# A change to a kernel

A Trainium2 kernel in raw Bass. Each change is traced through the code before it is run; then its result is given, and at the end why.

## The inputs

From the reference program:

~~~python
kernel_name = 'mk_conv_preact_d2_conv_nchw64_r2_66e8d2'
~~~

The reference program's inputs, by name, type and shape:

~~~text
x: float32 [16, 32, 64, 64]
L0_conv_w: float32 [32, 32, 3, 3]
L0_conv_b: float32 [32]
L0_conv_w_child: float32 [32, 32, 3, 3]
L0_conv_b_child: float32 [32]
L0_conv_gate: float32 [1]
L1_conv_dictionary: float32 [512, 256]
~~~

## The kernel

This version passes the check below. Parts that the changes do not touch are left out, as marked.

~~~python
import numpy as np
import concourse.bass as bass
import concourse.mybir as mybir
from contextlib import ExitStack
F32 = mybir.dt.float32
BF16 = mybir.dt.bfloat16
U32 = mybir.dt.uint32
ALU = mybir.AluOpType
ACT = mybir.ActivationFunctionType
AX = mybir.AxisListType
def build_program(nc, x_in, w_in, b_in, wc_in, bc_in, gate_in, dict_in, out):
    IMAGES, C, H, W = x_in.shape
    P = 128
    ATOM_DIM, ATOMS = dict_in.shape
    PATCH = 4
    GR = H // PATCH
    PIX = GR * W
    PAD_W = W + 2
    STEPS = 5
    IMG_R = 4
    ROUNDS = IMAGES // IMG_R
    TILES = 4
    CHUNKS = ATOMS // P
    TAPS = 9
    HALF = PIX // 2
    GN_EPS = 1e-5
    DIAG_EPS = 1e-5
    SCALE_EPS = 1e-5
    NORM_EPS = 1e-10
    JUNK = 6
    ctx = ExitStack()
    with ctx:
        def sb(name, shape, dt=F32):
            return ctx.enter_context(nc.sbuf_tensor(name, shape, dt))
        def sem(name):
            return ctx.enter_context(nc.semaphore(name))
        gram_dram = nc.dram_tensor("gram", [ATOMS, ATOMS], F32, kind="Internal").ap()
# ... lines 38 to 40 left out
        center = sb("center", [P, P])
        iota = sb("iota", [P, ATOMS])
        rank = sb("rank", [P, 8])
        w_taps = sb("w_taps", [P, 3, P])
        w_mid = sb("w_mid", [P, IMG_R, P])
        w_sum = sb("w_sum", [P, 2])
        w_scale = sb("w_scale", [P, 4])
        gate = sb("gate", [P, 2])
        b_raw = sb("b_raw", [P, 2])
        b_eff = sb("b_eff", [P, 1])
        d_sb = sb("d_sb", [P, PATCH, ATOMS])
        d_t = sb("d_t", [P, CHUNKS, PATCH, P])
        xa = sb("xa", [P, IMG_R, GR + 1, PAD_W])
        sum_x = sb("sum_x", [P, 2, IMG_R])
        sum_1 = sb("sum_1", [P, 3, IMG_R])
        gn = sb("gn", [P, 2, 12, IMG_R])
        xb = sb("xb", [P, 2, GR, PAD_W])
        x1 = sb("x1", [P, IMAGES, PIX])
# ... lines 59 to 89 left out
        w_raw = spare[:, 0, 0:2 * C * TAPS].rearrange("p (i n) -> p i n", i=2)
# ... lines 91 to 98 left out
        h = [ctx.enter_context(nc.psum_tensor(f"h{s}", [P, TILES, ATOMS], F32)) for s in range(2)]
        conv_ps = ctx.enter_context(nc.psum_tensor("conv_ps", [P, 2, HALF], F32))
        back_ps = [ctx.enter_context(nc.psum_tensor(f"back_ps{b}", [P, 2, 2 * P], F32)) for b in range(2)]
        const_done = sem("const_done")
        w_loaded = sem("w_loaded")
        d_loaded = sem("d_loaded")
        pads_zero = sem("pads_zero")
        w_sum_ready = sem("w_sum_ready")
# ... lines 107 to 119 left out
        xa_loaded = [sem(f"xa_loaded{m}") for m in range(IMG_R)]
        xb_loaded = [sem(f"xb_loaded{m}") for m in range(2)]
        x_stats = sem("x_stats")
        x_stats_ps = sem("x_stats_ps")
        x_var = sem("x_var")
        x_root = sem("x_root")
        x_params = sem("x_params")
        x_normed = sem("x_normed")
        w_mid_ready = sem("w_mid_ready")
# ... lines 129 to 131 left out
        y_stats_ps = sem("y_stats_ps")
        y_var = sem("y_var")
        y_root = sem("y_root")
        y_params = sem("y_params")
# ... lines 136 to 149 left out
        y_stored = sem("y_stored")
        dve_step = sem("dve_step")
# ... lines 152 to 154 left out
        held = {eng: sem(f"held_{name}") for name, eng in (('pool', nc.gpsimd), ('pe', nc.tensor), ('act', nc.scalar), ('dve', nc.vector))}
        def hold(eng, signal, value):
            eng.wait_ge(signal, value)
            eng.sem_inc(held[eng], 1)
        @block.sync
        def _(sp):
            for i, (w_d, b_d) in enumerate([(w_in, b_in), (wc_in, bc_in)]):
                for q in range(PATCH):
                    part = slice(q * C, (q + 1) * C)
                    sp.dma_start(w_raw[part, i, :], w_d.rearrange("o i a b -> o (i a b)")).then_inc(w_loaded, 16)
                    sp.dma_start(b_raw[part, i:i + 1], b_d.rearrange("(o i) -> o i", i=1)).then_inc(w_loaded, 16)
            sp.dma_start(gate[:, 0:1], gate_in.rearrange("(a b) -> a b", a=1).to_broadcast([P, 1])).then_inc(w_loaded, 16)
            def source(n):
                return x_in[n] if isinstance(n, int) else x_in[bass.ds(n, 1)].rearrange("a c r w -> (a c) r w")
            def load_a(n, m):
                src = source(n)
                for q in range(PATCH - 1):
                    sp.dma_start(xa[q * C:(q + 1) * C, m, 0:GR, 1:W + 1], src[:, q:H:PATCH, :]).then_inc(xa_loaded[m], 16)
                sp.dma_start(xa[3 * C:4 * C, m, 1:GR + 1, 1:W + 1], src[:, PATCH - 1:H:PATCH, :]).then_inc(xa_loaded[m], 16)
            def load_b(n, m):
                src = source(n)
                for q in range(PATCH - 1):
                    sp.dma_start(xb[q * C:(q + 1) * C, m % 2, 0:GR, 1:W + 1], src[:, q + 1:H:PATCH, :]).then_inc(xb_loaded[m % 2], 16)
                sp.dma_start(xb[3 * C:4 * C, m % 2, 0:GR - 1, 1:W + 1], src[:, PATCH:H:PATCH, :]).then_inc(xb_loaded[m % 2], 16)
            sp.wait_ge(pads_zero, 1)
            load_a(0, 0)
            load_a(1, 1)
            d_view = dict_in.rearrange("(c r x) a -> r c (x a)", r=PATCH, x=PATCH)
            for q in range(PATCH):
                sp.dma_start(d_sb[q * C:(q + 1) * C, :, :].rearrange("p x a -> p (x a)"), d_view[q]).then_inc(d_loaded, 16)
            load_a(2, 2)
            load_a(3, 3)
            load_b(0, 0)
            load_b(1, 1)
            sp.wait_ge(gram_sb_done, 1)
            sp.dma_start(gram_dram.rearrange("(k p) a -> p k a", p=P), gram[:, :, :]).then_inc(gram_stored, 16)
            def loads_ahead(f, more=True):
                for m in range(IMG_R):
                    n = IMG_R * f + m
                    if more or m + 2 < IMG_R:
                        sp.wait_ge(conv_done, 2 * n + 2)
                        load_b(n + 2, m)
                    if more:
                        load_a(n + IMG_R, m)
            def store(r, m):
                n = IMG_R * r + m
                sp.wait_ge(y_done, 2 * n + 4)
                dst = out[n] if isinstance(n, int) else out[bass.ds(n, 1)].rearrange("a c r w -> (a c) r w")
                for q in range(PATCH):
                    part = slice(q * C, (q + 1) * C)
                    src = x1[part, n, :] if isinstance(n, int) else x1[part, bass.ds(n, 1), :].rearrange("p a n -> p (a n)")
                    sp.dma_start(dst[:, q:H:PATCH, :], src.rearrange("p (g w) -> p g w", w=W)).then_inc(y_stored, 16)
            def body(r, front, more, behind):
                if behind:
                    store(r - 1, 0)
                if front:
                    loads_ahead(r + 1, more)
                if behind:
                    for m in range(1, IMG_R):
                        store(r - 1, m)
# ... lines 215 to 219 left out
            body(ROUNDS - 1, False, False, True)
            for m in range(IMG_R):
                store(ROUNDS - 1, m)
            sp.wait_ge(y_stored, 16 * PATCH * IMAGES)
        @block.gpsimd
        def _(pool):
            n = 0
            def step(ins):
                nonlocal n
                n += 1
                ins.then_inc(pool_step, 1)
                pool.wait_ge(pool_step, n)
            step(nc.gpsimd.memset(ident[:, :], 0.0))
            step(nc.gpsimd.memset(same_channel[:, :], 0.0))
            step(nc.gpsimd.memset(center[:, :], 0.0))
            step(nc.gpsimd.memset(ones[:, :], 1.0))
            step(nc.gpsimd.iota(iota_i[:, :], pattern=[[1, ATOMS]], base=0, channel_multiplier=0))
            def put_ones(t, offset):
                step(nc.gpsimd.affine_select(out=t, in_=t, compare_op=ALU.not_equal, fill=1.0,
                                             base=-offset, pattern=[[1, t.shape[1]]], channel_multiplier=-1))
            put_ones(ident[:, :], 0)
            for q in range(1 - PATCH, PATCH):
                put_ones(same_channel[:, :], q * C)
            put_ones(center[:, 0:P // 2], 0)
            put_ones(center[:, P // 2:P], -C)
            nc.gpsimd.tensor_copy(iota[:, :], iota_i[:, :]).then_inc(const_done, 1)
            def gather(r, s, k):
                hold(pool, idx_ready[s], (STEPS - 1) * r + k + 1)
                for t in range(TILES):
                    pool.indirect_dma_start(out=rows[s][:, k, t, :], out_offset=None, in_=gram_dram[:, :],
                                            in_offset=bass.IndirectOffsetOnAxis(ap=idx_u[s][:, k, t:t + 1], axis=0)
                                            ).then_inc(rows_in[s][k], 16)
            pool.wait_ge(gram_stored, 16)
            pool_base = n
            def sum_picked(r, m):
                for t in range(2):
                    hold(pool, picked_ready, 2 * (IMG_R * r + m) + t + 1)
                    for j in range(1, STEPS):
                        last = nc.gpsimd.tensor_tensor(picked[:, m % 2, t, 0, :], picked[:, m % 2, t, 0, :],
                                                       picked[:, m % 2, t, j, :], ALU.add)
                        if j < STEPS - 1:
                            count = pool_base + 2 * (STEPS - 2) * (IMG_R * r + m) + (STEPS - 2) * t + j
                            last.then_inc(pool_step, 1)
                            hold(pool, pool_step, count)
                    last.then_inc(coef_ready, 1)
            def body(r, behind):
                for k in range(STEPS - 1):
                    for s in range(2):
                        gather(r, s, k)
                        if behind and (s, k) == (0, 2):
                            sum_picked(r - 1, 2)
                if behind:
                    sum_picked(r - 1, 3)
                sum_picked(r, 0)
                sum_picked(r, 1)
            body(0, False)
            with pool.Fori(1, ROUNDS) as r:
                body(r, True)
            sum_picked(ROUNDS - 1, 2)
            sum_picked(ROUNDS - 1, 3)
        @block.tensor
        def _(pe):
            def mm(dst, lhs, rhs, start, stop, skip=False):
                return nc.tensor.matmul(dst, lhs, rhs, start=start, stop=stop, skip_group_check=skip)
            pe.sem_inc(coef_t_ps, 2)
# ... lines 285 to 288 left out
            for c in range(PATCH):
                last = mm(conv_ps[:, 1, 0:ATOMS], ones[:, :], d_tmp[:, c, :], c == 0, c == PATCH - 1)
            last.then_inc(d_sq_ps, 1)
            def x_sums(f):
                pe.wait_ge(x_stats, 2 * IMG_R * (f + 1))
                mm(conv_ps[:, 0, 0:2 * IMG_R], same_channel[:, :], sum_x[:, :, :].rearrange("p a m -> p (a m)"),
                   True, True).then_inc(x_stats_ps, 1)
            pe.wait_ge(w_ready, 1)
            x_sums(0)
# ... lines 298 to 307 left out
            def y_sums(f):
                pe.wait_ge(y_stats, IMG_R * (f + 1))
                mm(conv_ps[:, 0, 0:3 * IMG_R], same_channel[:, :], sum_1[:, :, :].rearrange("p a m -> p (a m)"),
                   True, True).then_inc(y_stats_ps, 1)
# ... lines 312 to 325 left out
            def correlate(f, s):
                pe.wait_ge(z_done, IMG_R * f + 2 * s + 2)
                if not (isinstance(f, int) and f == 0):
                    pe.wait_ge(h_read[s], STEPS * f)
                for t in range(TILES):
                    zt = z[:, 2 * s + t // 2, t % 2 * HALF:(t % 2 + 1) * HALF].rearrange("p (n c) -> p c n", c=PATCH)
                    for c in range(PATCH):
                        last = mm(h[s][:, t, :], zt[:, c, :], d_sb[:, c, :], t % 2 == 0 and c == 0, c == PATCH - 1, True)
                    if t % 2:
                        last.then_inc(h_ready[s], 1)
            def update(r, s, k):
                pe.wait_ge(rows_in[s][k], 16 * TILES * (r + 1))
                for t in range(TILES):
                    pe.wait_ge(diag_ready[s], TILES * (r * (STEPS - 1) + k) + t + 1)
                    for j in range(k + 1):
                        last = mm(h[s][:, t, :], diag[s][:, t, j, :], rows[s][:, j, t, :], False, j == k, True)
                    if t % 2:
                        last.then_inc(h_ready[s], 1)
            def coef_transposes(r, m):
                n = IMG_R * r + m
                pe.wait_ge(coef_ready, 2 * n + 2)
                pe.wait_ge(y_done, 2 * n + 2)
                for k in range(CHUNKS):
                    for t in range(2):
                        last = nc.tensor.transpose(back_ps[0][:, k, t * P:(t + 1) * P],
                                                   picked[:, m % 2, t, 0, k * P:(k + 1) * P], ident[:, :])
                last.then_inc(coef_t_ps, 1)
            def reconstruct(r, m):
                n = IMG_R * r + m
                pe.wait_ge(coef_t_done, n + 1)
                for half in (1, 0):
                    for c2 in range(2):
                        c = 2 * half + c2
                        if isinstance(n, int):
                            res = x1[:, n, c:PIX:PATCH]
                        else:
                            res = x1[:, bass.ds(n, 1), c:PIX:PATCH].rearrange("p a n -> p (a n)")
                        mm(back_ps[half][:, c2, :], ident[:, :], res, c2 == 0, False, True)
                        for k in range(CHUNKS):
                            last = mm(back_ps[half][:, c2, :], d_t[:, k, c, :], coef_t[:, k, :], False,
                                      k == CHUNKS - 1, True)
                    last.then_inc(recon_ps, 1)
            for m in range(IMG_R):
                conv(0, m)
# ... lines 370 to 372 left out
            correlate(0, 0)
            def body(r, front, behind):
                f = r + 1
                b = r - 1
                correlate(r, 1)
                if front:
                    x_sums(f)
                if behind:
                    coef_transposes(b, 0)
                    reconstruct(b, 0)
                update(r, 0, 0)
                if behind:
                    coef_transposes(b, 1)
                update(r, 1, 0)
                if front:
                    conv(f, 0)
                update(r, 0, 1)
                if front:
                    conv(f, 1)
                update(r, 1, 1)
                if front:
                    conv(f, 2)
                if behind:
                    reconstruct(b, 1)
                update(r, 0, 2)
                if front:
                    conv(f, 3)
                update(r, 1, 2)
                if front:
                    y_sums(f)
                update(r, 0, 3)
                if behind:
                    coef_transposes(b, 2)
                    reconstruct(b, 2)
                update(r, 1, 3)
                if behind:
                    coef_transposes(b, 3)
                    reconstruct(b, 3)
                if front:
                    correlate(f, 0)
# ... lines 413 to 418 left out
                reconstruct(ROUNDS - 1, m)
        @block.scalar
        def _(act):
            act.wait_ge(w_loaded, 16 * (4 * PATCH + 1))
            nc.scalar.activation(gate[:, 1:2], gate[:, 0:1], ACT.Sigmoid).then_inc(gate_done, 1)
            def x_statistics(f, m):
                hold(act, xa_loaded[m], 16 * PATCH * (f + 1))
                for i, func in enumerate((ACT.Copy, ACT.Square)):
                    n = 2 * m + i
                    if n >= 3:
                        hold(act, x_stats, 2 * IMG_R * f + n - 2)
                    nc.scalar.activation(unread[:, n % 3], xa[:, m, :, 1:W + 1], func,
                                         accum_out=sum_x[:, i, m:m + 1]).then_inc(x_stats, 1)
            def root(ready, done, which, f):
                act.wait_ge(ready, f + 1)
                nc.scalar.activation(gn[:, which, 5, :], gn[:, which, 4, :], ACT.Sqrt).then_inc(done, 1)
            def norm_x(f, m):
                if m == 0:
                    act.wait_ge(x_params, f + 1)
                act.wait_ge(xb_loaded[m % 2], 16 * PATCH * (2 * f + m // 2 + 1))
                bias, scale = gn[:, 0, 9, m:m + 1], gn[:, 0, 8, m:m + 1]
                inner = slice(0, (PATCH - 1) * C)
                for part in (xa[:, m, 1:GR], xa[inner, m, 0:1], xb[:, m % 2, 0:GR - 1], xb[inner, m % 2, GR - 1:GR]):
                    n_part = part.shape[0]
                    last = nc.scalar.activation(part[:, :, 1:W + 1], part[:, :, 1:W + 1], ACT.Identity,
                                                bias=bias[0:n_part], scale=scale[0:n_part])
                last.then_inc(x_normed, 1)
            def image_of(t, n):
                return t[:, n, :] if isinstance(n, int) else t[:, bass.ds(n, 1), :].rearrange("p a n -> p (a n)")
            def out_conv(f, m):
                n = IMG_R * f + m
                hold(act, conv_done, 2 * n + 2)
                for b in range(2):
                    nc.scalar.activation(image_of(x1, n)[:, b * HALF:(b + 1) * HALF], conv_ps[:, b, :], ACT.Identity,
                                         bias=gn[:, 0, 10, m:m + 1], accum_out=sum_1[:, b, m:m + 1]).then_inc(x1_done, 1)
                hold(act, x1_done, 2 * n + 2)
                nc.scalar.activation(z[:, m, :], image_of(x1, n), ACT.Square, accum_out=sum_1[:, 2, m:m + 1]
                                     ).then_inc(y_stats, 1)
            def norm_y(f, m):
                n = IMG_R * f + m
                if m == 0:
                    hold(act, y_params, f + 1)
                nc.scalar.activation(z[:, m, :], image_of(x1, n), ACT.Identity,
                                     bias=gn[:, 1, 9, m:m + 1], scale=gn[:, 1, 8, m:m + 1]).then_inc(z_done, 1)
            def scores(r, s, k):
                for b in range(2):
                    act.wait_ge(h_ready[s], 2 * (STEPS * r + k) + b + 1)
                    if b == 0 and not (isinstance(r, int) and r == 0 and k == 0):
                        act.wait_ge(h_read[s], STEPS * r + k)
                    nc.scalar.activation(score[s][:, 2 * b:2 * b + 2, :], h[s][:, 2 * b:2 * b + 2, :], ACT.Abs
                                         ).then_inc(score_ready[s], 1)
            def diags(r, s, k):
                act.wait_ge(dx_ready[s], (STEPS - 1) * r + k + 1)
                if not (isinstance(r, int) and r == 0 and k == 0):
                    act.wait_ge(h_ready[s], 2 * (STEPS * r + k) + 2)
                for t in range(TILES):
                    for j in range(k + 1):
                        last = nc.scalar.activation(diag[s][:, t, j, :], ident[:, :], ACT.Copy, scale=dx[s][:, t, j:j + 1])
                    last.then_inc(diag_ready[s], 1)
            def copy_coef(r, m):
                n = IMG_R * r + m
                act.wait_ge(coef_t_ps, n + 3)
                nc.scalar.activation(coef_t[:, :, :], back_ps[0][:, :, :], ACT.Copy, scale=-1.0).then_inc(coef_t_done, 1)
            def out_back(r, m):
                n = IMG_R * r + m
                dst = image_of(x1, n).rearrange("p (n c) -> p c n", c=PATCH)
                for q, half in enumerate((1, 0)):
                    hold(act, recon_ps, 2 * n + q + 1)
                    nc.scalar.activation(dst[:, 2 * half:2 * half + 2, :], back_ps[half][:, :, :], ACT.Copy).then_inc(y_done, 1)
            act.sem_inc(y_done, 2)
            x_statistics(0, 0)
            x_statistics(0, 1)
            act.wait_ge(d_loaded, 16 * PATCH)
            nc.scalar.activation(d_tmp[:, :, :], d_sb[:, :, :], ACT.Square).then_inc(d_sq, 1)
            x_statistics(0, 2)
            x_statistics(0, 3)
            act.wait_ge(d_nrm, 1)
            nc.scalar.activation(d_norm[:, 1, :], d_norm[:, 0, :], ACT.Sqrt).then_inc(d_root, 1)
            root(x_var, x_root, 0, 0)
            act.wait_ge(d_t_ps, 1)
            for k in range(CHUNKS):
                last = nc.scalar.activation(d_t[:, k, :, :].rearrange("p c n -> p (c n)"),
                                            back_ps[k][:, :, :].rearrange("p a n -> p (a n)"), ACT.Copy)
            last.then_inc(d_t_done, 1)
            norm_x(0, 0)
            norm_x(0, 1)
# ... lines 505 to 512 left out
            def body(r, front, behind):
# ... lines 514 to 520 left out
                    root(x_var, x_root, 0, f)
                if behind:
                    copy_coef(b, 0)
                if front:
                    norm_x(f, 0)
                if behind:
                    out_back(b, 0)
                diags(r, 0, 0)
                scores(r, 0, 1)
                if behind:
                    copy_coef(b, 1)
                if front:
# ... lines 533 to 587 left out
        def _(dve):
            v = nc.vector
            n = 0
            def step(ins):
                nonlocal n
                n += 1
                ins.then_inc(dve_step, 1)
                return n
            def after(count):
                dve.wait_ge(dve_step, count)
            def sync():
                after(n)
            def restart():
                nonlocal n
                sync()
                dve.sem_clear(dve_step)
                n = 0
# ... lines 605 to 607 left out
            sync()
            for m in range(IMG_R):
                step(v.memset(xa[3 * C:4 * C, m, 0, :], 0.0))
                step(v.memset(xa[:, m, GR, :], 0.0))
            for m in range(2):
                step(v.memset(xb[3 * C:4 * C, m, GR - 1, :], 0.0))
            sync()
# ... lines 615 to 622 left out
                for k in range(STEPS):
                    step(v.memset(n_inv[s][:, :, k, k:k + 1], 1.0))
            step(v.memset(w_taps[:, :, :], 0.0))
            def variance(f, which, sums, done):
                g = gn[:, which]
                dve.wait_ge(sums, f + 1)
                first = 1 - which
                c = step(v.tensor_scalar(g[:, first:3, :].rearrange("p a m -> p (a m)"),
                                         conv_ps[:, 0, 0:(3 - first) * IMG_R], 1.0 / (H * W), None, ALU.mult))
                if which:
                    after(c)
                    c = step(v.tensor_tensor(g[:, 1, :], g[:, 0, :], g[:, 1, :], ALU.add))
                after(c)
                c = step(v.tensor_tensor(g[:, 3, :], g[:, 1, :], g[:, 1, :], ALU.mult))
                after(c)
                c = step(v.tensor_tensor(g[:, 3, :], g[:, 2, :], g[:, 3, :], ALU.subtract))
                after(c)
                v.tensor_scalar(g[:, 4, :], g[:, 3, :], 0.0, GN_EPS, ALU.max, ALU.add).then_inc(done, 1)
            def norm_params(f, which, root_done, done):
                g = gn[:, which]
                dve.wait_ge(root_done, f + 1)
                step(v.reciprocal(g[:, 6, :], g[:, 5, :]))
                sync()
                step(v.tensor_tensor(g[:, 6, :], g[:, 6, :], g[:, 4, :], ALU.mult))
                sync()
                step(v.tensor_tensor(g[:, 7, :], g[:, 5, :], g[:, 6, :], ALU.add))
                sync()
                step(v.tensor_scalar(g[:, 7, :], g[:, 7, :], 0.5, None, ALU.mult))
                sync()
                step(v.reciprocal(g[:, 8, :], g[:, 7, :]))
                step(v.tensor_scalar(g[:, 10, :], g[:, 1, :], b_eff[:, 0:1], None, ALU.add))
                sync()
                v.scalar_tensor_tensor(out=g[:, 9, :], in0=g[:, 1, :], scalar=-1.0, in1=g[:, 8, :],
                                       op0=ALU.mult, op1=ALU.mult).then_inc(done, 1)
            def middle_weights(f):
                for m in range(IMG_R):
                    c = step(v.scalar_tensor_tensor(out=w_mid[:, m, :], in0=center[:, :], scalar=gn[:, 0, 7, m:m + 1],
                                                    in1=w_taps[:, 1, :], op0=ALU.mult, op1=ALU.add))
                after(c)
                dve.sem_inc(w_mid_ready, 1)
            def scan(r, s, k, other=iter(())):
                first = []
                for t in range(TILES):
                    if t % 2 == 0:
                        hold(dve, score_ready[s], 2 * (STEPS * r + k) + t // 2 + 1)
                    first.append(step(v.max(out=top[s][:, t, :], in_=score[s][:, t, :])))
                    next(other, None)
                for t in range(TILES):
                    after(first[t])
                    step(v.max_index(out=top_i[s][:, t, :], in_max=top[s][:, t, :], in_values=score[s][:, t, :]))
                    next(other, None)
                    next(other, None)
                for _ in other:
                    pass
            def select(r, s, k, other=iter(())):
                sync()
                if k == 0:
                    step(v.memset(x_neg[s][:, :, 1:STEPS], 0.0))
                    step(v.tensor_copy(idx_u[s][:, 0, :], top_i[s][:, :, 0]))
                    c = step(v.tensor_copy(idx[s][:, :, 0], top_i[s][:, :, 0]))
                else:
                    by_rank = rank[:, :].rearrange("p (a c) -> p a c", a=1).to_broadcast([P, TILES, 8])
                    if k == 1:
                        step(v.tensor_tensor(keep[s][:, :, :], top_i[s][:, :, :],
                                             idx[s][:, :, 0:1].to_broadcast([P, TILES, 8]), ALU.not_equal))
                        c = step(v.tensor_tensor(enc[s][:, :, :], top_i[s][:, :, :], by_rank, ALU.add))
                        next(other, None)
                    else:
                        i8 = top_i[s][:, :, :].rearrange("p t (c a) -> p t c a", a=1).to_broadcast([P, TILES, 8, k])
                        old = idx[s][:, :, 0:k].rearrange("p t (a j) -> p t a j", a=1).to_broadcast([P, TILES, 8, k])
                        c = step(v.tensor_tensor(free[s][:, :, :, 0:k], i8, old, ALU.not_equal))
                        step(v.tensor_tensor(enc[s][:, :, :], top_i[s][:, :, :], by_rank, ALU.add))
                        after(c)
                        c = step(v.tensor_reduce(keep[s][:, :, :], free[s][:, :, :, 0:k], AX.X, ALU.min))
                        next(other, None)
                    after(c)
                    c = step(v.tensor_tensor(enc[s][:, :, :], enc[s][:, :, :], keep[s][:, :, :], ALU.mult))
                    next(other, None)
                    after(c)
                    c = step(v.tensor_reduce(best[s][:, :], enc[s][:, :, :], AX.X, ALU.max))
                    next(other, None)
                    after(c)
                    c = step(v.tensor_scalar(idx_u[s][:, k, :], best[s][:, :], 1023, None, ALU.bitwise_and))
                    next(other, None)
                    after(c)
                    c = step(v.tensor_copy(idx[s][:, :, k], idx_u[s][:, k, :]))
                    next(other, None)
                after(c)
                if k < STEPS - 1:
                    dve.sem_inc(idx_ready[s], 1)
                else:
                    step(v.tensor_copy(idx_last[s][:, :, :], idx[s][:, :, :]))
            junk_n = [0]
            def pick(s, t, k, source, dst):
                if junk_n[0] >= JUNK:
                    after(junk_c[junk_n[0] % JUNK])
                junk_c[junk_n[0] % JUNK] = step(v.scalar_tensor_tensor(
                    out=junk[:, junk_n[0] % JUNK, :], in0=iota[:, :], scalar=idx[s][:, t, k:k + 1],
                    in1=source, op0=ALU.is_equal, op1=ALU.mult, accum_out=dst))
                junk_n[0] += 1
            junk_c = [0] * JUNK
            def extract(r, s, k, other=iter(())):
                for j in range(k):
                    if j == k - 1:
                        dve.wait_ge(rows_in[s][j], 16 * TILES * (r + 1))
                    for t in range(TILES):
                        pick(s, t, k, rows[s][:, j, t, :], g_at[s][:, t, j:j + 1])
                        next(other, None)
                for t in range(TILES):
                    pick(s, t, k, h[s][:, t, :], h_at[s][:, t:t + 1])
                    next(other, None)
                for _ in other:
                    pass
            def solve(r, s, k):
                T = TILES
                sync()
                dve.sem_inc(h_read[s], 1)
                if k > 0:
                    g_b = g_at[s][:, :, 0:k].rearrange("p t (a j) -> p t a j", a=1).to_broadcast([P, T, k, k])
                    c = step(v.tensor_tensor(prod[s][:, :, 0:k, 0:k], n_inv[s][:, :, 0:k, 0:k], g_b, ALU.mult))
                    yield
                    after(c)
                    c = step(v.tensor_reduce(w_vec[s][:, :, 0:k], prod[s][:, :, 0:k, 0:k], AX.X, ALU.add))
                    yield
                    after(c)
                    c = step(v.tensor_tensor(a_vec[s][:, :, 0:k], w_vec[s][:, :, 0:k], rd[s][:, :, 0:k], ALU.mult))
                    yield
                    after(c)
                    c = step(v.tensor_tensor(aw[s][:, :, 0:k], a_vec[s][:, :, 0:k], w_vec[s][:, :, 0:k], ALU.mult))
                    a_b = a_vec[s][:, :, 0:k].rearrange("p t (a i) -> p t a i", a=1).to_broadcast([P, T, k, k])
                    c2 = step(v.tensor_tensor(prod[s][:, :, 0:k, 0:k],
                                              n_inv[s][:, :, 0:k, 0:k].rearrange("p t i j -> p t j i"), a_b, ALU.mult))
                    yield
                    after(c)
                    c = step(v.tensor_reduce(d_neg[s][:, :], aw[s][:, :, 0:k], AX.X, ALU.add, negate=True))
                    after(c2)
                    c2 = step(v.tensor_reduce(n_inv[s][:, :, k, 0:k], prod[s][:, :, 0:k, 0:k], AX.X, ALU.add, negate=True))
                    yield
                    after(c)
                    c = step(v.tensor_scalar(d_k[s][:, :], d_neg[s][:, :], 1.0, DIAG_EPS, ALU.add, ALU.max))
                    yield
                    after(c)
                    c = step(v.reciprocal(rd[s][:, :, k], d_k[s][:, :]))
                    yield
                    after(c)
                c = step(v.scalar_tensor_tensor(out=c_neg[s][:, :], in0=h_at[s][:, :], scalar=-1.0, in1=rd[s][:, :, k],
                                                op0=ALU.mult, op1=ALU.mult))
                yield
                after(c)
                c_b = c_neg[s][:, :].rearrange("p (t a) -> p t a", a=1).to_broadcast([P, T, k + 1])
                c = step(v.tensor_tensor(dx[s][:, :, 0:k + 1], n_inv[s][:, :, k, 0:k + 1], c_b, ALU.mult))
                yield
                after(c)
                if k < STEPS - 1:
                    dve.sem_inc(dx_ready[s], 1)
                if k == 0:
                    step(v.tensor_copy(x_neg[s][:, :, 0], dx[s][:, :, 0]))
                else:
                    total = x_neg[s] if k < STEPS - 1 else x_last[s]
                    step(v.tensor_tensor(total[:, :, 0:k + 1], x_neg[s][:, :, 0:k + 1], dx[s][:, :, 0:k + 1], ALU.add))
            def scatter(r, m):
                hold(dve, coef_t_ps, IMG_R * r + m + 1)
                for t in range(2):
                    tile = 2 * (m % 2) + t
                    for j in range(STEPS):
                        c = step(v.tensor_scalar(picked[:, m % 2, t, j, :], iota[:, :], idx_last[m // 2][:, tile, j:j + 1],
                                                 x_last[m // 2][:, tile, j:j + 1], ALU.is_equal, ALU.mult))
                        yield
                    after(c)
                    dve.sem_inc(picked_ready, 1)
            def together(*parts):
                parts = list(parts)
                while parts:
                    parts = [p for p in parts if next(p, parts) is not parts]
            dve.wait_ge(w_loaded, 16 * (4 * PATCH + 1))
            step(v.tensor_reduce(w_sum[:, :], w_raw[:, :, :], AX.X, ALU.add, apply_absolute_value=True))
            sync()
            dve.sem_inc(w_sum_ready, 1)
            dve.wait_ge(w_sum_ps, 1)
            step(v.tensor_scalar(w_scale[:, 0:2], conv_ps[:, 0, 0:2], 1.0 / (PATCH * C * C * TAPS), SCALE_EPS, ALU.mult, ALU.max))
            sync()
            step(v.tensor_scalar(w_scale[:, 2:4], w_scale[:, 0:2], 0.5, None, ALU.mult))
            dve.wait_ge(gate_done, 1)
            sync()
            for i in range(2):
# ... lines 808 to 829 left out
            sync()
            dve.sem_inc(w_ready, 1)
            dve.wait_ge(const_done, 1)
            variance(0, 0, x_stats_ps, x_var)
            dve.wait_ge(d_sq_ps, 1)
            step(v.tensor_copy(d_norm[:, 0, :], conv_ps[:, 1, 0:ATOMS]))
            sync()
            dve.sem_inc(d_nrm, 1)
            norm_params(0, 0, x_root, x_params)
            dve.wait_ge(d_root, 1)
            step(v.reciprocal(d_norm[:, 2, :], d_norm[:, 1, :]))
            sync()
# ... lines 842 to 850 left out
                step(v.tensor_tensor(d_sb[:, c, :], d_sb[:, c, :], d_norm[:, 2, :], ALU.mult))
            sync()
            dve.sem_inc(d_ready, 1)
            middle_weights(0)
            dve.wait_ge(gram_ps, 1)
            for k in range(CHUNKS):
                step(v.tensor_copy(gram[:, k, :], h[0][:, 2 * k, :]))
# ... lines 858 to 860 left out
                                            in1=gram[:, k, k * P:(k + 1) * P], op0=ALU.mult, op1=ALU.add))
            sync()
            dve.sem_inc(gram_sb_done, 1)
            variance(0, 1, y_stats_ps, y_var)
            norm_params(0, 1, y_root, y_params)
            def body(r, front, behind):
                f = r + 1
                restart()
                junk_n[0] = 0
                nothing = iter(())
                for k in range(STEPS):
                    rows_of = scatter(r - 1, k + 1) if behind and k in (1, 2) else nothing
                    scan(r, 0, k, solve(r, 1, k - 1) if k else nothing)
                    select(r, 0, k, rows_of)
                    if front and k == 0:
                        variance(f, 0, x_stats_ps, x_var)
                    extract(r, 0, k)
                    if front and k == 0:
                        norm_params(f, 0, x_root, x_params)
                        middle_weights(f)
                    if front and k == 3:
                        variance(f, 1, y_stats_ps, y_var)
                    scan(r, 1, k, solve(r, 0, k))
                    if k == STEPS - 1:
                        rows_of = scatter(r, 0)
                    select(r, 1, k, rows_of)
                    if k < STEPS - 1:
                        together(rows_of)
                    if front and k == 3:
                        norm_params(f, 1, y_root, y_params)
                    extract(r, 1, k)
                together(solve(r, 1, STEPS - 1), rows_of)
                together(scatter(r, 1))
            body(0, True, False)
            with dve.Fori(1, ROUNDS - 1) as r:
                body(r, True, True)
            body(ROUNDS - 1, False, True)
            for m in range(2, IMG_R):
                together(scatter(ROUNDS - 1, m))
_INS = ['x', 'L0_conv_w', 'L0_conv_b', 'L0_conv_w_child', 'L0_conv_b_child', 'L0_conv_gate', 'L1_conv_dictionary']
def kernel(**inputs):
    import numpy as _np
    import concourse.bacc as _bacc
    from concourse import mybir as _mybir
    from concourse.bass_utils import run_bass_kernel_spmd as _run
    nc = _bacc.Bacc("TRN2", target_bir_lowering=False, num_devices=1)
    arrays, args = {}, []
    for name in _INS:
        a = _np.ascontiguousarray(inputs[name])
        arrays[f"in_{name}"] = a
        args.append(nc.dram_tensor(f"in_{name}", a.shape, _mybir.dt.from_np(a.dtype), kind="ExternalInput").ap())
    result = nc.dram_tensor("out_0", inputs['x'].shape, _mybir.dt.float32, kind="ExternalOutput").ap()
    build_program(nc, *args, result)
    r = _run(nc, [arrays], core_ids=[0])
    return r.results[0]["out_0"]
~~~

## The check

Each version is built for the chip and then run in the instruction-level simulator with its race detector on. The run must end, and the outputs must be finite and agree with the reference within bounds. A version can fail by a data race, a semaphore race, a deadlock, NaN or inf, wrong values, a read of memory that it has not written, or a refusal by the build. The simulator fills memory that was never written with NaN and refuses most reads of bytes that still belong to an earlier tile. The race detector takes semaphore waits and drains, with what follows from them, as order. Queue order serves between TensorE's matmuls and transposes, except in the row-tile case below; on another engine it does not order a compute instruction's write after an earlier compute instruction's read, whatever the distance. It also counts as data races, when nothing orders them, two engines on one PSUM bank and 32-partition quadrant, reads included; two matmuls from different row tiles of one tiling mode into one bank and quadrant; and two Pool instructions in which different Q7 cores both read or both write the same 16 partitions, the cores being counted from each operand's start partition. A wait on an engine's compute instruction covers its earlier compute instructions. Most reads of SBUF or PSUM bytes last written under another tensor's name are refused, padding included.

## Change 1, to the kernel above

~~~diff
--- before.py
+++ after.py
@@ -100,6 +100,7 @@
         conv_ps = ctx.enter_context(nc.psum_tensor("conv_ps", [P, 2, HALF], F32))
         back_ps = [ctx.enter_context(nc.psum_tensor(f"back_ps{b}", [P, 2, 2 * P], F32)) for b in range(2)]
         const_done = sem("const_done")
+        gate_loaded = sem("gate_loaded")
         w_loaded = sem("w_loaded")
         d_loaded = sem("d_loaded")
         pads_zero = sem("pads_zero")
@@ -158,26 +159,31 @@
             eng.sem_inc(held[eng], 1)
         @block.sync
         def _(sp):
-            for i, (w_d, b_d) in enumerate([(w_in, b_in), (wc_in, bc_in)]):
-                for q in range(PATCH):
-                    part = slice(q * C, (q + 1) * C)
-                    sp.dma_start(w_raw[part, i, :], w_d.rearrange("o i a b -> o (i a b)")).then_inc(w_loaded, 16)
-                    sp.dma_start(b_raw[part, i:i + 1], b_d.rearrange("(o i) -> o i", i=1)).then_inc(w_loaded, 16)
-            sp.dma_start(gate[:, 0:1], gate_in.rearrange("(a b) -> a b", a=1).to_broadcast([P, 1])).then_inc(w_loaded, 16)
+            def rows_by_group(image):
+                return image.rearrange("c (g q) w -> q c g w", q=PATCH)
             def source(n):
                 return x_in[n] if isinstance(n, int) else x_in[bass.ds(n, 1)].rearrange("a c r w -> (a c) r w")
+            first = slice(0, 3 * C)
+            last = slice(3 * C, 4 * C)
             def load_a(n, m):
                 src = source(n)
-                for q in range(PATCH - 1):
-                    sp.dma_start(xa[q * C:(q + 1) * C, m, 0:GR, 1:W + 1], src[:, q:H:PATCH, :]).then_inc(xa_loaded[m], 16)
-                sp.dma_start(xa[3 * C:4 * C, m, 1:GR + 1, 1:W + 1], src[:, PATCH - 1:H:PATCH, :]).then_inc(xa_loaded[m], 16)
+                sp.dma_start(xa[first, m, 0:GR, 1:W + 1],
+                             rows_by_group(src)[0:3]).then_inc(xa_loaded[m], 16)
+                sp.dma_start(xa[last, m, 1:GR + 1, 1:W + 1], src[:, PATCH - 1:H:PATCH, :]).then_inc(xa_loaded[m], 16)
             def load_b(n, m):
                 src = source(n)
-                for q in range(PATCH - 1):
-                    sp.dma_start(xb[q * C:(q + 1) * C, m % 2, 0:GR, 1:W + 1], src[:, q + 1:H:PATCH, :]).then_inc(xb_loaded[m % 2], 16)
-                sp.dma_start(xb[3 * C:4 * C, m % 2, 0:GR - 1, 1:W + 1], src[:, PATCH:H:PATCH, :]).then_inc(xb_loaded[m % 2], 16)
-            sp.wait_ge(pads_zero, 1)
+                sp.dma_start(xb[first, m % 2, 0:GR, 1:W + 1],
+                             rows_by_group(src)[1:4]).then_inc(xb_loaded[m % 2], 16)
+                sp.dma_start(xb[last, m % 2, 0:GR - 1, 1:W + 1], src[:, PATCH:H:PATCH, :]).then_inc(xb_loaded[m % 2], 16)
+            def for_all_groups(t):
+                return t.rearrange("(a o) n -> a o n", a=1).to_broadcast([PATCH, C, t.shape[1]])
+            sp.dma_start(gate[:, 0:1], gate_in.rearrange("(a b) -> a b", a=1).to_broadcast([P, 1])).then_inc(gate_loaded, 16)
             load_a(0, 0)
+            for i, (w_d, b_d) in enumerate([(w_in, b_in), (wc_in, bc_in)]):
+                sp.dma_start(w_raw[:, i, :],
+                             for_all_groups(w_d.rearrange("o i a b -> o (i a b)"))).then_inc(w_loaded, 16)
+                sp.dma_start(b_raw[:, i:i + 1],
+                             for_all_groups(b_d.rearrange("(o i) -> o i", i=1))).then_inc(w_loaded, 16)
             load_a(1, 1)
             d_view = dict_in.rearrange("(c r x) a -> r c (x a)", r=PATCH, x=PATCH)
             for q in range(PATCH):
@@ -200,10 +206,8 @@
                 n = IMG_R * r + m
                 sp.wait_ge(y_done, 2 * n + 4)
                 dst = out[n] if isinstance(n, int) else out[bass.ds(n, 1)].rearrange("a c r w -> (a c) r w")
-                for q in range(PATCH):
-                    part = slice(q * C, (q + 1) * C)
-                    src = x1[part, n, :] if isinstance(n, int) else x1[part, bass.ds(n, 1), :].rearrange("p a n -> p (a n)")
-                    sp.dma_start(dst[:, q:H:PATCH, :], src.rearrange("p (g w) -> p g w", w=W)).then_inc(y_stored, 16)
+                src = x1[:, n, :] if isinstance(n, int) else x1[:, bass.ds(n, 1), :].rearrange("p a n -> p (a n)")
+                sp.dma_start(rows_by_group(dst), src.rearrange("p (g w) -> p g w", w=W)).then_inc(y_stored, 16)
             def body(r, front, more, behind):
                 if behind:
                     store(r - 1, 0)
@@ -220,7 +224,7 @@
             body(ROUNDS - 1, False, False, True)
             for m in range(IMG_R):
                 store(ROUNDS - 1, m)
-            sp.wait_ge(y_stored, 16 * PATCH * IMAGES)
+            sp.wait_ge(y_stored, 16 * IMAGES)
         @block.gpsimd
         def _(pool):
             n = 0
@@ -419,10 +423,10 @@
                 reconstruct(ROUNDS - 1, m)
         @block.scalar
         def _(act):
-            act.wait_ge(w_loaded, 16 * (4 * PATCH + 1))
+            act.wait_ge(gate_loaded, 16)
             nc.scalar.activation(gate[:, 1:2], gate[:, 0:1], ACT.Sigmoid).then_inc(gate_done, 1)
             def x_statistics(f, m):
-                hold(act, xa_loaded[m], 16 * PATCH * (f + 1))
+                hold(act, xa_loaded[m], 16 * 2 * (f + 1))
                 for i, func in enumerate((ACT.Copy, ACT.Square)):
                     n = 2 * m + i
                     if n >= 3:
@@ -435,7 +439,7 @@
             def norm_x(f, m):
                 if m == 0:
                     act.wait_ge(x_params, f + 1)
-                act.wait_ge(xb_loaded[m % 2], 16 * PATCH * (2 * f + m // 2 + 1))
+                act.wait_ge(xb_loaded[m % 2], 16 * 2 * (2 * f + m // 2 + 1))
                 bias, scale = gn[:, 0, 9, m:m + 1], gn[:, 0, 8, m:m + 1]
                 inner = slice(0, (PATCH - 1) * C)
                 for part in (xa[:, m, 1:GR], xa[inner, m, 0:1], xb[:, m % 2, 0:GR - 1], xb[inner, m % 2, GR - 1:GR]):
@@ -486,6 +490,7 @@
                     hold(act, recon_ps, 2 * n + q + 1)
                     nc.scalar.activation(dst[:, 2 * half:2 * half + 2, :], back_ps[half][:, :, :], ACT.Copy).then_inc(y_done, 1)
             act.sem_inc(y_done, 2)
+            act.wait_ge(pads_zero, 1)
             x_statistics(0, 0)
             x_statistics(0, 1)
             act.wait_ge(d_loaded, 16 * PATCH)
@@ -521,11 +526,11 @@
                     root(x_var, x_root, 0, f)
                 if behind:
                     copy_coef(b, 0)
-                if front:
-                    norm_x(f, 0)
                 if behind:
                     out_back(b, 0)
                 diags(r, 0, 0)
+                if front:
+                    norm_x(f, 0)
                 scores(r, 0, 1)
                 if behind:
                     copy_coef(b, 1)
@@ -608,7 +613,7 @@
             sync()
             for m in range(IMG_R):
                 step(v.memset(xa[3 * C:4 * C, m, 0, :], 0.0))
-                step(v.memset(xa[:, m, GR, :], 0.0))
+                step(v.memset(xa[0:3 * C, m, GR, :], 0.0))
             for m in range(2):
                 step(v.memset(xb[3 * C:4 * C, m, GR - 1, :], 0.0))
             sync()
@@ -623,43 +628,67 @@
                 for k in range(STEPS):
                     step(v.memset(n_inv[s][:, :, k, k:k + 1], 1.0))
             step(v.memset(w_taps[:, :, :], 0.0))
+            def together(*parts):
+                parts = list(parts)
+                while parts:
+                    for part in list(parts):
+                        if next(part, parts) is parts:
+                            parts.remove(part)
+                        else:
+                            yield
+            def run(*parts):
+                for _ in together(*parts):
+                    pass
             def variance(f, which, sums, done):
                 g = gn[:, which]
                 dve.wait_ge(sums, f + 1)
                 first = 1 - which
                 c = step(v.tensor_scalar(g[:, first:3, :].rearrange("p a m -> p (a m)"),
                                          conv_ps[:, 0, 0:(3 - first) * IMG_R], 1.0 / (H * W), None, ALU.mult))
+                yield
                 if which:
                     after(c)
                     c = step(v.tensor_tensor(g[:, 1, :], g[:, 0, :], g[:, 1, :], ALU.add))
+                    yield
                 after(c)
                 c = step(v.tensor_tensor(g[:, 3, :], g[:, 1, :], g[:, 1, :], ALU.mult))
+                yield
                 after(c)
                 c = step(v.tensor_tensor(g[:, 3, :], g[:, 2, :], g[:, 3, :], ALU.subtract))
+                yield
                 after(c)
                 v.tensor_scalar(g[:, 4, :], g[:, 3, :], 0.0, GN_EPS, ALU.max, ALU.add).then_inc(done, 1)
             def norm_params(f, which, root_done, done):
                 g = gn[:, which]
                 dve.wait_ge(root_done, f + 1)
-                step(v.reciprocal(g[:, 6, :], g[:, 5, :]))
-                sync()
-                step(v.tensor_tensor(g[:, 6, :], g[:, 6, :], g[:, 4, :], ALU.mult))
-                sync()
-                step(v.tensor_tensor(g[:, 7, :], g[:, 5, :], g[:, 6, :], ALU.add))
-                sync()
-                step(v.tensor_scalar(g[:, 7, :], g[:, 7, :], 0.5, None, ALU.mult))
-                sync()
-                step(v.reciprocal(g[:, 8, :], g[:, 7, :]))
-                step(v.tensor_scalar(g[:, 10, :], g[:, 1, :], b_eff[:, 0:1], None, ALU.add))
-                sync()
-                v.scalar_tensor_tensor(out=g[:, 9, :], in0=g[:, 1, :], scalar=-1.0, in1=g[:, 8, :],
-                                       op0=ALU.mult, op1=ALU.mult).then_inc(done, 1)
-            def middle_weights(f):
-                for m in range(IMG_R):
-                    c = step(v.scalar_tensor_tensor(out=w_mid[:, m, :], in0=center[:, :], scalar=gn[:, 0, 7, m:m + 1],
-                                                    in1=w_taps[:, 1, :], op0=ALU.mult, op1=ALU.add))
-                after(c)
-                dve.sem_inc(w_mid_ready, 1)
+                c = step(v.reciprocal(g[:, 6, :], g[:, 5, :]))
+                yield
+                after(c)
+                c = step(v.tensor_tensor(g[:, 6, :], g[:, 6, :], g[:, 4, :], ALU.mult))
+                yield
+                after(c)
+                c = step(v.tensor_tensor(g[:, 7, :], g[:, 5, :], g[:, 6, :], ALU.add))
+                yield
+                after(c)
+                c = step(v.tensor_scalar(g[:, 7, :], g[:, 7, :], 0.5, None, ALU.mult))
+                yield
+                after(c)
+                c = step(v.reciprocal(g[:, 8, :], g[:, 7, :]))
+                c2 = step(v.tensor_scalar(g[:, 10, :], g[:, 1, :], b_eff[:, 0:1], None, ALU.add))
+                yield
+                after(c)
+                c = step(v.scalar_tensor_tensor(out=g[:, 9, :], in0=g[:, 1, :], scalar=-1.0, in1=g[:, 8, :],
+                                                op0=ALU.mult, op1=ALU.mult))
+                yield
+                after(c)
+                dve.sem_inc(done, 1)
+                if which == 0:
+                    for m in range(IMG_R):
+                        c = step(v.scalar_tensor_tensor(out=w_mid[:, m, :], in0=center[:, :], scalar=gn[:, 0, 7, m:m + 1],
+                                                        in1=w_taps[:, 1, :], op0=ALU.mult, op1=ALU.add))
+                        yield
+                    after(c)
+                    dve.sem_inc(w_mid_ready, 1)
             def scan(r, s, k, other=iter(())):
                 first = []
                 for t in range(TILES):
@@ -790,11 +819,7 @@
                         yield
                     after(c)
                     dve.sem_inc(picked_ready, 1)
-            def together(*parts):
-                parts = list(parts)
-                while parts:
-                    parts = [p for p in parts if next(p, parts) is not parts]
-            dve.wait_ge(w_loaded, 16 * (4 * PATCH + 1))
+            dve.wait_ge(w_loaded, 16 * 4)
             step(v.tensor_reduce(w_sum[:, :], w_raw[:, :, :], AX.X, ALU.add, apply_absolute_value=True))
             sync()
             dve.sem_inc(w_sum_ready, 1)
@@ -830,12 +855,12 @@
             sync()
             dve.sem_inc(w_ready, 1)
             dve.wait_ge(const_done, 1)
-            variance(0, 0, x_stats_ps, x_var)
+            run(variance(0, 0, x_stats_ps, x_var))
             dve.wait_ge(d_sq_ps, 1)
             step(v.tensor_copy(d_norm[:, 0, :], conv_ps[:, 1, 0:ATOMS]))
             sync()
             dve.sem_inc(d_nrm, 1)
-            norm_params(0, 0, x_root, x_params)
+            run(norm_params(0, 0, x_root, x_params))
             dve.wait_ge(d_root, 1)
             step(v.reciprocal(d_norm[:, 2, :], d_norm[:, 1, :]))
             sync()
@@ -851,7 +876,6 @@
                 step(v.tensor_tensor(d_sb[:, c, :], d_sb[:, c, :], d_norm[:, 2, :], ALU.mult))
             sync()
             dve.sem_inc(d_ready, 1)
-            middle_weights(0)
             dve.wait_ge(gram_ps, 1)
             for k in range(CHUNKS):
                 step(v.tensor_copy(gram[:, k, :], h[0][:, 2 * k, :]))
@@ -861,8 +885,8 @@
                                             in1=gram[:, k, k * P:(k + 1) * P], op0=ALU.mult, op1=ALU.add))
             sync()
             dve.sem_inc(gram_sb_done, 1)
-            variance(0, 1, y_stats_ps, y_var)
-            norm_params(0, 1, y_root, y_params)
+            run(variance(0, 1, y_stats_ps, y_var))
+            run(norm_params(0, 1, y_root, y_params))
             def body(r, front, behind):
                 f = r + 1
                 restart()
@@ -870,33 +894,33 @@
                 nothing = iter(())
                 for k in range(STEPS):
                     rows_of = scatter(r - 1, k + 1) if behind and k in (1, 2) else nothing
+                    beside = [nothing] * 3
+                    if front and k == 0:
+                        beside = [variance(f, 0, x_stats_ps, x_var), norm_params(f, 0, x_root, x_params), nothing]
+                    if front and k == 3:
+                        beside = [variance(f, 1, y_stats_ps, y_var), nothing, norm_params(f, 1, y_root, y_params)]
                     scan(r, 0, k, solve(r, 1, k - 1) if k else nothing)
                     select(r, 0, k, rows_of)
-                    if front and k == 0:
-                        variance(f, 0, x_stats_ps, x_var)
-                    extract(r, 0, k)
-                    if front and k == 0:
-                        norm_params(f, 0, x_root, x_params)
-                        middle_weights(f)
-                    if front and k == 3:
-                        variance(f, 1, y_stats_ps, y_var)
-                    scan(r, 1, k, solve(r, 0, k))
+                    extract(r, 0, k, beside[0])
+                    scan(r, 1, k, together(solve(r, 0, k), beside[1]))
                     if k == STEPS - 1:
                         rows_of = scatter(r, 0)
                     select(r, 1, k, rows_of)
+                    if not front and k == STEPS - 1:
+                        run(rows_of)
+                        run(scatter(r, 1))
                     if k < STEPS - 1:
-                        together(rows_of)
-                    if front and k == 3:
-                        norm_params(f, 1, y_root, y_params)
-                    extract(r, 1, k)
-                together(solve(r, 1, STEPS - 1), rows_of)
-                together(scatter(r, 1))
+                        run(rows_of)
+                    extract(r, 1, k, beside[2])
+                run(solve(r, 1, STEPS - 1), rows_of)
+                if front:
+                    run(scatter(r, 1))
             body(0, True, False)
             with dve.Fori(1, ROUNDS - 1) as r:
                 body(r, True, True)
             body(ROUNDS - 1, False, True)
             for m in range(2, IMG_R):
-                together(scatter(ROUNDS - 1, m))
+                run(scatter(ROUNDS - 1, m))
 _INS = ['x', 'L0_conv_w', 'L0_conv_b', 'L0_conv_w_child', 'L0_conv_b_child', 'L0_conv_gate', 'L1_conv_dictionary']
 def kernel(**inputs):
     import numpy as _np
~~~

### Trace

1. Hunks in order.
- New semaphore `gate_loaded`.
- SP prologue: weight and bias loads become 4 broadcast DMAs on `w_loaded`; the gate DMA moves to `gate_loaded`; `load_a` and `load_b` go from 4 DMAs to 2; `sp.wait_ge(pads_zero, 1)` is removed.
- `store`: one DMA per image; the final `y_stored` wait becomes `16 * IMAGES`.
- ACT: waits on `gate_loaded`; `xa_loaded` and `xb_loaded` thresholds use 2 in place of `PATCH`; `act.wait_ge(pads_zero, 1)` is added.
- ACT body: `norm_x(f, 0)` moves behind `diags(r, 0, 0)`.
- DVE: the memset of `xa` row `GR` shrinks to partitions `0:3*C`.
- DVE: `together`, `variance` and `norm_params` become generators; `middle_weights` is folded into `norm_params`; `run` is added.
- DVE: `w_loaded` wait becomes `16 * 4`; prologue calls are wrapped in `run`.
- DVE body: statistics are interleaved through `beside`; for `not front`, `scatter(r, 0)` and `scatter(r, 1)` are drained before `extract(r, 1, 4)`.

2. DMA counts. `w_loaded`: 2 × 2 DMAs × 16 = 64 = `16 * 4`. `gate_loaded`: 16. `xa_loaded[m]`: 32 per load, so the wait is 32 at f = 0 and 64 at f = 1. `xb_loaded[0]`: 32 for (f, m) = (0, 0), 64 for (0, 2), 96 for (1, 0). `y_stored`: 16 per image. Each threshold is the full count of loads issued so far, and reloads stay behind `conv_done`. The counts agree.

3. Access patterns. With C = 32, `rows_by_group(src)[0:3]` is [3, 32, GR, W] against 96 partitions × GR × W; partition q·C + c gets row g·4 + q, as the old loop did. `[1:4]` gives rows q + 1. The store maps the same way. `for_all_groups` repeats only the source; the Trainium skill (DMA: Bandwidth & Descriptors) allows a repeated source and says a small outer dimension only limits the number of engines. The full increment of 16 still arrives. The SBUF side keeps partitions in dim 0.

4. Removed `pads_zero` wait: do loads and memsets overlap? `xa[3C:4C, m, 0]` is zeroed, and the load there writes rows 1..GR. `xa[0:3C, m, GR]` is zeroed, and the load writes rows 0..GR−1. `xb[3C:4C, m, GR-1]` is zeroed against loaded rows 0..GR−2. The printed memsets are disjoint from the loads. Lines 605 to 607 are left out. The readers in `x_statistics` now stand behind `act.wait_ge(pads_zero, 1)`, and PE follows through `x_normed`.

5. Moved `norm_x(f, 0)`. It waits for `x_params`, now raised inside `scan(r, 1, 0)`. `diags(r, 0, 0)` waits for `dx_ready[0]`, raised by `solve(r, 0, 0)` in the same scan. `norm_params` starts with `wait_ge(x_root, f + 1)`; ACT's `root` precedes `diags` and needs only `x_var` from `extract(r, 0, 0, beside[0])`. The scan needs `score_ready[1]` from `scores(r, 1, 0)`, whose place in the ACT body is left out. The printed lines form no cycle.

6. Generators and same-engine order. `extract` and `scan` both end in `for _ in other`, so everything passed in is drained. In `norm_params`, `c2` writes `g[:, 10]` and is never waited on directly. The later `after(c)` on the `g[:, 9]` instruction has a higher `dve_step` count and covers it before `sem_inc(done, 1)`. `g[:, 7]` is waited on before the `w_mid` writes read it. In the prologue `w_mid` moves earlier: `center` is behind `const_done`, and `w_taps` is behind the `sync()` before `w_ready`. The last `variance` instruction signals `done`, and the next use of `g[:, 4]` follows through `root_done`. These orders hold.

7. PSUM neighbours. `variance(f, 1)` reads `conv_ps` bank 0 after `y_stats_ps`. The next PE write there is `x_sums`, after `correlate(r+1, 1)`, which waits `h_read[1] ≥ 5(r+1)`, a later DVE point. `variance(f, 0)` is followed by `conv(f, 0)`, which is left out; `update(r, 0, 0)` before it waits on `diag_ready`, which follows `dx_ready[0]`, raised after the `sync()` in `solve`. That closes it.

8. The new block for the last round, r = R − 1, k = 4:
`run(rows_of)`, `run(scatter(r, 1))`, then `extract(r, 1, k, ...)`.
Which data do these read? `scatter(r, m)` uses `idx_last[m // 2]` and `x_last[m // 2]`, so m = 0 and 1 both read set 0. `solve(r, 0, 4)` writes `x_last[0]` in `scan(r, 1, 4)`, and the `sync()` opening `select(r, 1, 4)` covers it. The data are ready.

9. Can the holds in those scatters be met? `hold(dve, coef_t_ps, 4r + m + 1)`, with `coef_t_ps` starting at 2 and rising once per `coef_transposes`. After image n is transposed the value is n + 3. `scatter(r, 0)` needs 4r + 1, that is image 4r − 2 = (b, 2). `scatter(r, 1)` needs 4r + 2, image (b, 3). In PE's body `coef_transposes(b, 3)` follows `update(r, 1, 3)`, which needs `diags(r, 1, 3)` and `solve(r, 1, 3)`, issued in `scan(r, 0, 4)`. It waits `coef_ready ≥ 2n + 2` for n = 4b + 3, from Pool's `sum_picked(r - 1, 3)` after all gathers; `idx_ready[1]` for k = 3 and `scatter(r - 1, 3)` at k = 2 are both past. It also waits `y_done ≥ 2n + 2`, which is 2 + 2n, so `out_back(b, 2)` on ACT.

10. Is `out_back(b, 2)` blocked by `solve(r, 1, 4)`, now later than the scatter? ACT would have to wait on `h_read[1] ≥ 5r + 5`. `scores(r, 1, 4)` waits only 5r + 4; the value 5r + 5 is first needed by `scores(r+1, 1, 0)`, which does not exist in the last round. `diags` stops at k = 3. The order of the ACT tail is left out, but no printed ACT wait up to `out_back(b, 2)` depends on DVE work after this block.

11. `picked` slot reuse. `scatter(r, 1)` overwrites slot 1, last read by the transposes of (b, 3); the hold of step 9 is exactly that completion, and Pool's reads precede it through `coef_ready`. `picked_ready` still rises in image order, two per image. At the tail `run(solve(r, 1, 4), rows_of)` meets an exhausted generator, and `scatter(r, 1)` is not repeated because of `if front`. Then `scatter(R-1, 2)` reads `x_last[1]`.

12. Is that read ordered after the write of `x_last[1]`? Before the change the sequence was `solve(r, 1, 4)`, `scatter(r, 1)`, `scatter(r, 2)`: the `after(c)` inside `scatter(r, 1)` covered the final `step(v.tensor_tensor(total...))`. Now `solve(R-1, 1, 4)` ends with that write to `x_last[1]`, with no yield and no wait after it. `run(scatter(R-1, 2))` comes next: `hold(dve, coef_t_ps, 4r + 3)`, then `tensor_scalar` with `x_last[1][:, 0, 0:1]` as a pointer scalar. The hold waits for the transposes of image (r, 0), which follow `picked_ready` from `scatter(r, 0)`, issued before `solve(r, 1, 4)`. It carries no order from the write. `sem_inc(held)` is no wait. The Trainium skill (VectorE: DVE Perf Modes) states that a back-to-back DVE read-after-write through a per-partition scalar is read stale without a semaphore. No wait that covers the write, and no drain, separates the two instructions.

13. Weighing. Counts, access patterns and waits of steps 2 to 11 close. Step 12 leaves a write of `x_last[1]` and its immediate read on VectorE unordered on every schedule, at the end of the last round. A builder refusal of the mixed-rank DMAs is not supported by any printed line. The forecast is a data race on `x_last[1]` in `scatter(ROUNDS - 1, 2)`.

Verdict before the run: it fails with a data race (chance of passing: 7 in 100).

### Result

The version failed with a data race.

~~~text
RaceCondition: Single-core race (core 0)
READ(x_last1) without proper synchronization with prior op WRITE(x_last1) which is DVE instruction #1789, but this READ is only synchronized with DVE instructions through #1788.
Prior Instruction I-5751 : DVE TensorTensor wait:S[dve_step]>=403 out=[dt.float32@x_last1_set:[[20, 128], [1, 20]]] in=[dt.float32@x_neg1_set:[[20, 128], [1, 20]], dt.float32@dx1_set:[[20, 128], [1, 20]]] op=AluOpType.add  update:S[dve_step]++1
Current Instruction I-5754 : DVE TensorScalarPtr out=[dt.float32@picked_set:[[5120, 128], [1, 256]]] in=[dt.float32@iota_set:[[256, 128], [1, 256]], dt.float32@idx_last1_set:[[20, 128], [1, 1]], dt.float32@x_last1_set:[[20, 128], [1, 1]]] op0=AluOpType.is_equal reverse0=False op1=AluOpType.mult reverse1=False apply_transpose=False is_tensor_scalar_addr=False is_scalar_tensor_tensor=False is_tensor_tensor_scan=False negate_second_output=False  update:S[dve_step]++1
~~~

## Trying a fix

Step 12 found it: I-5751, DVE #1789, writes `x_last[1]`; I-5754, in `scatter(ROUNDS - 1, 2)`, is ordered only through #1788. A `dve_step` wait must stand between; one before the tail loop suffices, since `restart()` covers earlier rounds and the `sync()` in `select` covers `x_last[0]`.

~~~diff
--- before.py
+++ after.py
@@ -920,4 +920,5 @@
                 body(r, True, True)
             body(ROUNDS - 1, False, True)
+            sync()
             for m in range(2, IMG_R):
                 run(scatter(ROUNDS - 1, m))
~~~

`sync()` waits for `dve_step` to reach `n`, which counts the final write of `x_last[1]`, so both tail scatters follow it. Every counted instruction is already issued and depends on no later DVE work, so the wait can end; it changes no count and no space. The race stood near the end of the last round, so little remains to be hidden. The left-out ACT and PE tails are the remaining risk, a small one. Chance of passing: 89 in 100.

The patched version passed the check.

The run confirms the cause: with `sync()` the check passes; the patched version was not run on a chip. The patch cures the fault, because the wait reaches the count of the `x_last[1]` write. That write is the last counted step, so nothing beyond its completion is awaited. It gives up only the overlap of that write with the start of the tail scatters, and no part of the change. The printed lines show no other place to mend.

## Why change 1 failed

The deciding rule is the check's: waits and drains, not VectorE queue order, order a read after a write. Before the change, a wait meant for the scatter's own rows protected the write by chance. A chip is likely exposed too: the Trainium skill (VectorE: DVE Perf Modes) reports, measured on trn2, that a `[P, 1]` result of `tensor_reduce` used as the next VectorE instruction's per-partition scalar is read stale without a semaphore; the writer here is a `tensor_tensor`. Here the timing of the `coef_t_ps` wait could hide it (not run).

The trace in hindsight. The forecast was right. Step 12 decided it, and step 11 set it up. Steps 4, 5, 7, 9 and 10 rested partly on left-out lines (the first memsets, `conv`, the ACT body); step 3 rested on the builder accepting mixed-rank DMAs. The patched version differs from the failing one only by `sync()`, and its pass settles those doubts for the check: the merged DMAs build, the counts 64, 32 and `16 * IMAGES` hold, and the early scatter does not deadlock. The trace named no second fault.

To carry over. When a block of VectorE work is moved, list the earlier instructions that its internal waits, such as `after(c)`, happened to cover. Then check that each later access that conflicts with one of them is still ordered after it, by a wait on its count or a later one, by a chain of waits that starts from such a wait, or by an explicit drain.
